# A change to a kernel

A Trainium2 kernel in raw Bass. Each change is traced through the code before it is run; then its result is given, and at the end why.

## The inputs

From the reference program:

~~~python
kernel_name = 'mk_vit_tower_cls_d1_tok_img1024_r4_459782'
~~~

The reference program's inputs, by name, type and shape:

~~~text
x: float32 [16, 96, 96, 3]
cls_tok: float32 [1, 1, 256]
L0_tok_W_proj: float32 [256, 768]
L0_tok_b_proj: float32 [256]
L0_tok_pos_emb: float32 [36, 256]
L0_attn_W_qkv: float32 [256, 768]
L0_attn_b_qkv: float32 [768]
L0_attn_W_out: float32 [256, 256]
L0_attn_b_out: float32 [256]
L0_ffn_w_red: float32 [256, 16]
L0_ffn_wg: float32 [8, 16]
L0_ffn_w1: float32 [8, 256, 1024]
L0_ffn_b1: float32 [8, 1024]
L0_ffn_w2: float32 [8, 1024, 256]
L0_ffn_b2: float32 [8, 256]
~~~

## The kernel

This version passes the check below. Parts that the changes do not touch are left out, as marked.

~~~python
from contextlib import ExitStack
import numpy as np
import concourse.bass as bass
from concourse import mybir
ALU = mybir.AluOpType
ACT = mybir.ActivationFunctionType
F32 = mybir.dt.float32
BF16 = mybir.dt.bfloat16
U32 = mybir.dt.uint32
I32 = mybir.dt.int32
AX = mybir.AxisListType
B, PATCHES, D, HEADS, DH = 16, 36, 256, 16, 16
S = PATCHES + 1
T = B * S
P = 128
NT = -(-T // P)
TP = NT * P
TAIL = T - (NT - 1) * P
PD = 768
KE = PD // P
KD = D // P
HH = HEADS // KD
HS = HH * S
PAIRS = B // 2
UNITS = PAIRS * KD
ROW_B = 64
ROWS = ROW_B + S
GH = 3
CH = -(-HH // GH)
GS = GH * S
VW = DH + 1
VI = HEADS * VW
E, F = 8, 1024
FT = F // P
SLOTS = E * P
OVF = (T + E * (P - 1)) // P - E
RING = 4
EPS = 1e-5
FAR = 4096.0
NOROW = 1024
_F = {}
# ... lines 42 to 47 left out
NF = _at
_B = {}
# ... lines 50 to 53 left out
NB = _at
PROJ_AT = {2 * (-(-min(P * (j + 1), T) // (2 * S)) - 1) + 1 + 4: j for j in range(NT)}
STEPS = max(PROJ_AT) + 4
def constants():
    cf = np.zeros((P, NF), np.float32)
    p = np.arange(P)
    def put(name, v):
        a, b = _F[name]
        cf[:, a:b] = v
# ... lines 63 to 76 left out
    def putb(name, v):
        a, b = _B[name]
        cb[:, a:b] = v
    putb("ident", np.eye(P)[:, :ROW_B])
    causal = np.where(np.arange(S)[None] <= p[:, None], 0.0, -1e30)
    putb("causal", np.tile(causal, (1, HH)))
    putb("ones", 1.0)
    putb("before", p[:, None] < p[None])
    putb("token", np.stack([tok // 8, tok % 8, np.ones_like(tok)], -1).reshape(P, -1))
    sel = np.zeros((S + 1, TP), np.float32)
    t = np.arange(T)
    sel[t % S, t] = 1.0
    sel[S, t] = t % S > 0
    return cf, cb.astype(np.dtype("bfloat16")), sel
def vit_tower(nc, embed_in, table, w_qkv, b_qk, b_v, w_out, b_out, wg, w_red_t, w1, b1, w2, b2,
              cf_d, cb_d, sel_d, out):
    ctx = ExitStack()
    with ctx:
        def sb(name, shape, dt=F32):
            return ctx.enter_context(nc.sbuf_tensor(name, shape, dt))
        def sem(name):
            return ctx.enter_context(nc.semaphore(name))
        hz_d = nc.dram_tensor("hz_scratch", [TP, 2 * D], F32, kind="Internal").ap()
        cf = sb("cf", [P, NF])
        cb = sb("cb", [P, NB], BF16)
        def C(name):
            a, b = _F[name]
            return cf[:, a:b]
        def CB(name):
            a, b = _B[name]
            return cb[:, a:b]
        ident = C("ident")
        sel = sb("sel", [S + 1, TP])
        tab = sb("tab", [S + 1, D])
        wqkv = sb("wqkv", [P, KD, 3 * D])
        wout = sb("wout", [P, KD, D])
        bqk = sb("bqk", [P, 2 * KD])
# ... lines 114 to 126 left out
        G = sb("G", [P, KD, E])
        early = sb("early", [P, KE * (TP + D)])
        emb = early[:, :].rearrange("p (k n) -> p k n", k=KE)
        vbd = early[0:GS, 0:B * VI + VW]
        h = sb("h", [P, NT, D])
        xnt = sb("xnt", [P, KD, TP])
# ... lines 133 to 152 left out
        hz = sb("hz", [P, NT, 2 * D])
# ... lines 154 to 174 left out
        NTILE = E + OVF
# ... lines 176 to 194 left out
        def late(n):
            at[0] += n
            return early[:, at[0] - n:at[0]]
        rows = late(RING * 2 * D).rearrange("p (r n) -> p r n", r=RING)
        gt = late(2 * FT * P).rearrange("p (b f n) -> p b f n", b=2, f=FT)
        xt = late(2 * KD * P).rearrange("p (b k n) -> p b k n", b=2, k=KD)
        yout = late(2 * D).rearrange("p (b n) -> p b n", b=2)
        ysum = sb("ysum", [P, 2, D])
        w1s = sb("w1s", [P, RING, KD, F])
        w2s = sb("w2s", [P, RING, FT, D])
        thrice = [w[:, RING - 1, :, :].rearrange("p a b -> p (a b)")[:, 0:B * GS] for w in (w1s, w2s)]
        ps = ctx.enter_context(nc.psum_tensor("ps", [P, 8, 512], F32))
        BS, BP, BO, BV, BZ = 0, 2, 4, 6, 7
        cum = ps[:, 5, 64:64 + NT * E].rearrange("p (j e) -> p j e", e=E)
        cntp = ps[:, 5, 112:112 + E]
        lgp = [ps[:, bank, 320:320 + NT * E].rearrange("p (j e) -> p j e", e=E) for bank in (BZ, BV)]
        EARLY = 2
        infp = ps[:, 4, 128:128 + 6 * (E + OVF)].rearrange("p (t c) -> p t c", c=6)
        names = """loaded_sel loaded_tab loaded_cf loaded_cb loaded_wqkv loaded_wout loaded_bqk
            loaded_bv loaded_bout loaded_b1 loaded_b2 loaded_wg loaded_wred
            embedded h_saved veps_ready rstd_ready xn_ready xnt_ps xnt_ready thrice_ready
            wg_sq wg_norm wgn_ready wgnt_ps wgnt_ready g_ps g_ready bqs_ready
            qk_ps k_ready q_ready kbd_dve kbd_act v_zeroed v_ps v_ready pads_ready
            scores_ps shifted_ready probs_ready probst_ps probst_ready o_ps o_ready ot_ps ot_ready
            hb_ready proj_ps veps2_ready rstd2_ready h2_ready z_ready zt_ps zt_ready logits_ps
            hz_stored hot_ready low_ready elow_ready cum_ps info_ready place_ready info_ps slots_ready
            xt_ps xt_ready hidden_ps gelu_ready y_ps y_ready
            meta_ready oplace_ready oinfo_ps oslots_ready
            dve_chain""".split()
        q = {n: sem(n) for n in names}
        loaded_emb = [sem(f"loaded_emb{k}") for k in range(KE)]
        loaded_w = [sem(f"loaded_w{r}") for r in range(RING)]
        scattered = [sem(f"scattered{b}") for b in range(2)]
        gathered = [sem(f"gathered{r}") for r in range(RING)]
        block = ctx.enter_context(nc.Block())
        def used_columns(ap):
            return ap.rearrange("p (a s) -> p a s", a=2)[:, :, 0:S]
        def tile_of(t):
            b1t = b1s[:, t, :] if t < E else b1o[:, t - E, :]
            b2t = b2s[:, t, :] if t < E else b2o[:, t - E, :]
            return t % RING, b1t, b2t
        @block.sync
        def _(sp):
            for k in range(KE):
                sp.dma_start(emb[:, k, :], embed_in[k]).then_inc(loaded_emb[k], 16)
            sp.dma_start(wqkv[:, :, :], w_qkv.rearrange("(k p) n -> p k n", p=P)).then_inc(q["loaded_wqkv"], 16)
            sp.dma_start(wout[:, :, :], w_out.rearrange("(k p) n -> p k n", p=P)).then_inc(q["loaded_wout"], 16)
            def load_expert(t):
                r = t % RING
                if t >= RING:
                    sp.wait_ge(q["y_ps"], t - RING + 1)
                sp.dma_start(w1s[:, r, :, :], w1[t].rearrange("(k p) f -> p k f", p=P)).then_inc(loaded_w[r], 16)
                sp.dma_start(w2s[:, r, :, :], w2[t].rearrange("(k p) d -> p k d", p=P)).then_inc(loaded_w[r], 16)
            for t in range(RING - 1):
                load_expert(t)
            for j in range(NT):
                if j == 2:
                    sp.wait_ge(q["v_ps"], PAIRS)
                    load_expert(RING - 1)
                sp.wait_ge(q["z_ready"], j + 1)
                sp.dma_start(hz_d[j * P:(j + 1) * P, :], hz[:, j, :]).then_inc(q["hz_stored"], 16)
            for t in range(RING, E):
                load_expert(t)
            sp.wait_ge(q["meta_ready"], 1)
            n = sp.value_load(meta[0:1, OVF:OVF + 1], min_val=0, max_val=OVF)
            for i in range(OVF):
                with sp.If(n > i):
                    e = sp.value_load(meta[0:1, i:i + 1], min_val=0, max_val=E - 1)
                    r = (E + i) % RING
                    sp.wait_ge(q["y_ps"], E + i - RING + 1)
                    sp.dma_start(w1s[:, r, :, :],
                                 w1[bass.ds(e, 1)].rearrange("o (k p) f -> p (o k) f", p=P)).then_inc(loaded_w[r], 16)
                    sp.dma_start(w2s[:, r, :, :],
                                 w2[bass.ds(e, 1)].rearrange("o (k p) d -> p (o k) d", p=P)).then_inc(loaded_w[r], 16)
                    sp.dma_start(b1o[:, i, :],
                                 b1[bass.ds(e, 1)].rearrange("o p f -> p (o f)")).then_inc(loaded_w[r], 16)
                    sp.dma_start(b2o[:, i, :], b2[bass.ds(e, 1)].partition_broadcast(P).rearrange("p o d -> p (o d)"))\
                      .then_inc(loaded_w[r], 16)
            for b in range(2):
                sp.wait_ge(scattered[b], 16 * E // 2)
        @block.scalar
        def _(act):
# ... lines 277 to 281 left out
            act.dma_start(cb[:, :], cb_d).then_inc(q["loaded_cb"], 16)
            act.dma_start(bqk[:, :], b_qk).then_inc(q["loaded_bqk"], 16)
            act.dma_start(bv[:, :], b_v).then_inc(q["loaded_bv"], 16)
            act.dma_start(bout[:, :], b_out.partition_broadcast(P)).then_inc(q["loaded_bout"], 16)
            act.dma_start(b1s[:, :, :], b1.rearrange("e p f -> p e f")).then_inc(q["loaded_b1"], 16)
            act.dma_start(b2s[:, :, :], b2.partition_broadcast(P)).then_inc(q["loaded_b2"], 16)
            for j in range(NT):
                act.wait_ge(q["embedded"], j + 1)
                nc.scalar.activation(h[:, j, :], ps[:, j, 0:D], ACT.Copy).then_inc(q["h_saved"], 1)
            for j in range(NT):
                act.wait_ge(q["xnt_ps"], j + 1)
                nc.scalar.activation(xnt[:, :, j * P:(j + 1) * P],
                                     ps[:, 5 + 2 * (j % 2), 0:KD * P].rearrange("p (k n) -> p k n", k=KD),
                                     ACT.Copy).then_inc(q["xnt_ready"], 1)
            act.wait_ge(q["xnt_ready"], NT)
            for k in range(KD):
                nc.scalar.activation(thrice[k].rearrange("p (b r s) -> p b r s", r=GH, s=S),
                                     xnt[:, k, 0:T].rearrange("p (b s) -> p b s", s=S).unsqueeze(2)
                                     .to_broadcast([P, B, GH, S]), ACT.Copy).then_inc(q["thrice_ready"], 1)
            act.wait_ge(q["bqs_ready"], 1)
            act.wait_ge(q["pads_ready"], 1)
            for c in range(KD):
                act.wait_ge(q["qk_ps"], KD + c + 1)
                nc.scalar.activation(qt[:, c, 0:T].rearrange("p (a n) -> p a n", a=2),
                                     ps[:, 2 + 2 * c:4 + 2 * c, 0:T // 2],
                                     ACT.Identity, bias=bqs[:, c:c + 1], scale=DH ** -0.5).then_inc(q["q_ready"], 1)
            act.wait_ge(q["k_ready"], 2)
            act.wait_ge(q["loaded_cf"], 16)
            for hd in range(5, HH):
                nc.scalar.activation(kbd[:, 1, :, hd, :], kt[:, 1, :].rearrange("p (b s) -> p b s", s=S), ACT.Copy,
                                     scale=C("kmask")[:, hd:hd + 1]).then_inc(q["kbd_act"], 1)
            act.wait_ge(q["loaded_bv"], 16)
            zj = 0
            for i in range(STEPS):
# ... lines 316 to 320 left out
                if 0 <= i - 1 < UNITS:
                    u = i - 1
                    act.wait_ge(q["probst_ps"], u + 1)
                    if u >= 2:
                        act.wait_ge(q["o_ps"], u - 1)
                    nc.scalar.activation(probst[:, u % 2, :], ps[0:GS, BP + u % 2, 0:CH * ROWS], ACT.Copy)\
                        .then_inc(q["probst_ready"], 1)
                if 0 <= i - 3 < UNITS:
# ... lines 329 to 334 left out
                if i - 2 in PROJ_AT:
# ... lines 336 to 339 left out
                    nc.scalar.activation(zt[:, j % 2, :, :],
                                         ps[:, BZ, 0:KD * P].rearrange("p (k n) -> p k n", k=KD),
                                         ACT.Copy).then_inc(q["zt_ready"], 1)
            act.wait_ge(q["low_ready"], 1)
            nc.scalar.activation(elow[:, :, :], low[:, :, :], ACT.Exp).then_inc(q["elow_ready"], 1)
            act.wait_ge(q["loaded_b1"], 16)
            def gelu(t):
                b1t = tile_of(t)[1]
                if t >= 2:
                    act.wait_ge(q["y_ps"], t - 1)
                for f in range(FT):
                    if f % 4 == 0:
                        act.wait_ge(q["hidden_ps"], 2 * t + f // 4 + 1)
                    nc.scalar.activation(gt[:, t % 2, f, :],
                                         ps[:, 2 * (t % 2) + f // 4, (f % 4) * P:(f % 4 + 1) * P],
                                         ACT.Gelu, bias=b1t[:, f:f + 1]).then_inc(q["gelu_ready"], 1)
# ... lines 356 to 359 left out
            for i in range(OVF):
                with act.If(n > i):
                    act.wait_ge(loaded_w[i % RING], 32 * 2 + 64)
                    gelu(E + i)
        @block.tensor
        def _(pe):
            pe.wait_ge(q["wgn_ready"], 1)
            nc.tensor.transpose(ps[0:16, BZ, 0:E], wgn[:, :], ident[0:E, 0:E]).then_inc(q["wgnt_ps"], 1)
            pe.wait_ge(q["wgnt_ready"], 1)
            pe.wait_ge(q["loaded_wred"], 16)
            for k in range(KD):
                m = nc.tensor.matmul(ps[:, BZ, 16 + k * E:16 + (k + 1) * E], wredt[:, k * P:(k + 1) * P], wgnt[:, :],
                                     start=True, stop=True)
            m.then_inc(q["g_ps"], 1)
# ... lines 374 to 376 left out
            for j in range(NT):
                nc.tensor.matmul(ps[:, j, 0:D], sel[:, j * P:(j + 1) * P], tab[:, :], start=True, stop=False)
            def embed(k, j):
                return nc.tensor.matmul(ps[:, j, 0:D], emb[:, k, j * P:(j + 1) * P], emb[:, k, TP:TP + D],
                                        start=False, stop=(k == KE - 1))
            for k in range(KE - 3):
# ... lines 383 to 387 left out
            for j in range(NT):
                for k in range(KE - 3, KE):
                    m = embed(k, j)
                m.then_inc(q["embedded"], 1)
            def turn_normalised(j):
                pe.wait_ge(q["xn_ready"], j + 1)
                if j >= 2:
                    pe.wait_ge(q["xnt_ready"], j - 1)
                for k in range(KD):
                    m = nc.tensor.transpose(ps[:, 5 + 2 * (j % 2), k * P:(k + 1) * P], xn[:, j, k * P:(k + 1) * P], ident)
                m.then_inc(q["xnt_ps"], 1)
            HALF = T // 2
            for j in range(-(-HALF // P)):
                turn_normalised(j)
            pe.wait_ge(q["loaded_wqkv"], 16)
            pe.wait_ge(q["h_saved"], NT)
            pe.wait_ge(q["g_ready"], 1)
            pe.wait_ge(q["xnt_ready"], -(-HALF // P))
            for a in range(2):
                for n, (col, bank) in enumerate(((D, 0), (D + P, 6), (0, 2), (P, 4))):
                    for k in range(KD):
                        m = nc.tensor.matmul(ps[:, bank + a, 0:HALF], wqkv[:, k, col:col + P],
                                             xnt[:, k, a * HALF:(a + 1) * HALF], start=(k == 0), stop=(k == KD - 1))
                    if a:
                        m.then_inc(q["qk_ps"], 1)
                if a == 0:
                    for j in range(-(-HALF // P), NT):
                        turn_normalised(j)
                    pe.wait_ge(q["xnt_ready"], NT)
            def values(pair):
                if pair >= 1:
                    pe.wait_ge(q["v_ready"], pair)
                else:
                    pe.wait_ge(q["k_ready"], 2)
                    pe.wait_ge(q["thrice_ready"], KD)
                for a in range(2):
                    t0 = (2 * pair + a) * GS
                    for k in range(KD):
                        lhs = thrice[k][:, t0:t0 + GS]
                        m = nc.tensor.matmul(ps[0:GS, BV, a * D:(a + 1) * D], lhs, wqkv[:, k, 2 * D:3 * D],
                                             start=(k == 0), stop=(k == KD - 1))
                m.then_inc(q["v_ps"], 1)
            def scores(u):
                pair, c = u // 2, u % 2
                bank = BS + u % 2
                if u < 2:
                    pe.wait_ge(q["q_ready"], u + 1)
                    pe.wait_ge(q["kbd_dve"], (HH, HH + 5)[u])
                    if u:
                        pe.wait_ge(q["kbd_act"], HH - 5)
                else:
                    pe.wait_ge(q["shifted_ready"], u - 1)
                for a, w in ((0, ROW_B), (1, S)):
                    t0 = (2 * pair + a) * S
                    nc.tensor.matmul(ps[a * ROW_B:a * ROW_B + w, bank, 0:HS], qt[:, c, t0:t0 + w],
                                     kbd[:, c, 2 * pair + a, :, :].rearrange("p h s -> p (h s)"), start=True, stop=False)
                for a, w in ((0, ROW_B), (1, S)):
                    m = nc.tensor.matmul(ps[a * ROW_B:a * ROW_B + w, bank, 0:HS], CB("ident")[0:S, 0:w],
                                         CB("causal")[0:S, :], start=False, stop=True)
                m.then_inc(q["scores_ps"], 1)
            def transposed(u):
                pe.wait_ge(q["probs_ready"], u + 1)
                if u >= 2:
                    pe.wait_ge(q["probst_ready"], u - 1)
                for g in range(CH):
                    m = nc.tensor.transpose(ps[0:GS, BP + u % 2, g * ROWS:(g + 1) * ROWS],
                                            probs[:, u % 2, g * GS:(g + 1) * GS], ident[0:ROWS, 0:ROWS])
                m.then_inc(q["probst_ps"], 1)
            def attend(u):
                pair, c = u // 2, u % 2
                pe.wait_ge(q["probst_ready"], u + 1)
                pe.wait_ge(q["v_ready"], pair + 1)
                if u >= 2:
                    pe.wait_ge(q["ot_ready"], u - 1)
                for g in range(CH):
                    col = 2 * pair * VI + (c * HH + g * GH) * VW
                    rhs = early[0:GS, col:col + 2 * VI].rearrange("p (a n) -> p a n", a=2)[:, :, 0:GH * VW]
                    dst = ps[0:ROWS, BO + u % 2, 0:2 * CH * GH * VW].rearrange("p (a n) -> p a n", a=2)
                    m = nc.tensor.matmul(dst[:, :, g * GH * VW:(g + 1) * GH * VW],
                                         probst[:, u % 2, g * ROWS:(g + 1) * ROWS], rhs, start=True, stop=True)
                m.then_inc(q["o_ps"], 1)
            def turned(u):
                pe.wait_ge(q["o_ready"], u + 1)
                nc.tensor.transpose(ps[:, BO + u % 2, 320:320 + ROWS], o[:, u % 2, :], ident[0:ROWS, 0:ROWS])\
                    .then_inc(q["ot_ps"], 1)
            pe.wait_ge(q["loaded_cb"], 16)
            pe.wait_ge(q["pads_ready"], 1)
            values(0)
            for i in range(STEPS):
                if i < UNITS:
                    scores(i)
                    if i % 2 == 0 and i // 2 + 1 < PAIRS:
                        values(i // 2 + 1)
                if 0 <= i - 1 < UNITS:
                    transposed(i - 1)
                if 0 <= i - 2 < UNITS:
                    attend(i - 2)
                if 0 <= i - 3 < UNITS:
                    turned(i - 3)
                if i - 3 in PROJ_AT:
                    j = PROJ_AT[i - 3]
                    pe.wait_ge(q["zt_ready"], j + 1)
                    if j == EARLY:
                        pe.wait_ge(q["v_ready"], PAIRS)
                    for k in range(KD):
                        m = nc.tensor.matmul(lgp[j >= EARLY][:, j, :], zt[:, j % 2, k, :], G[:, k, :],
                                             start=(k == 0), stop=(k == KD - 1))
                    m.then_inc(q["logits_ps"], 1)
                if i - 2 in PROJ_AT:
                    j = PROJ_AT[i - 2]
                    pe.wait_ge(q["z_ready"], j + 1)
                    for k in range(KD):
                        m = nc.tensor.transpose(ps[:, BZ, k * P:(k + 1) * P],
                                                hz[:, j, D + k * P:D + (k + 1) * P], ident)
                    m.then_inc(q["zt_ps"], 1)
                if i in PROJ_AT:
                    j = PROJ_AT[i]
                    if j == 0:
                        pe.wait_ge(q["loaded_wout"], 16)
                    else:
                        pe.wait_ge(q["zt_ready"], j)
                    pe.wait_ge(q["ot_ready"], i - 3)
                    for k in range(KD):
                        m = nc.tensor.matmul(ps[:, BZ, 0:D], ot[:, k, j * P:(j + 1) * P], wout[:, k, :],
                                             start=(k == 0), stop=(k == KD - 1))
                    m.then_inc(q["proj_ps"], 1)
            pe.wait_ge(q["hot_ready"], 1)
            hot_flat = hotb[:, :, :].rearrange("p j e -> p (j e)")
            nc.tensor.matmul(cum.rearrange("p j e -> p (j e)"), CB("before"), hot_flat, start=True, stop=False)
            for i in range(NT - 1):
                m = nc.tensor.matmul(cum[:, i + 1:NT, :], CB("ones"),
                                     hotb[:, i, :].unsqueeze(1).to_broadcast([P, NT - 1 - i, E]),
                                     start=False, stop=(i == NT - 2))
# ... lines 521 to 523 left out
            def slot_info(t, c):
                for j in range(NT):
                    m = nc.tensor.matmul(infp[:, t, :], place[:, j, c:c + P], info[:, j, :],
                                         start=(j == 0), stop=(j == NT - 1))
                return m
# ... lines 529 to 534 left out
            def turn_rows(t):
                pe.wait_ge(gathered[t % RING], 16 * (t // RING + 1))
                if t >= 2:
                    pe.wait_ge(q["xt_ready"], t - 1)
                for k in range(KD):
                    m = nc.tensor.transpose(ps[:, 6 + t % 2, k * P:(k + 1) * P],
                                            rows[:, t % RING, D + k * P:D + (k + 1) * P], ident)
                m.then_inc(q["xt_ps"], 1)
            def hidden(t):
                r = t % RING
                pe.wait_ge(loaded_w[r], 32 * (t // RING + 1) + (32 if t >= E else 0))
                pe.wait_ge(q["xt_ready"], t + 1)
                if t >= 2:
# ... lines 548 to 555 left out
            def down(t):
                r = t % RING
                if t >= 2:
                    pe.wait_ge(q["y_ready"], t - 1)
                for f in range(FT):
                    pe.wait_ge(q["gelu_ready"], FT * t + f + 1)
                    m = nc.tensor.matmul(ps[:, 4 + t % 2, 0:D], gt[:, t % 2, f, :], w2s[:, r, f, :],
                                         start=(f == 0), stop=(f == FT - 1))
                m.then_inc(q["y_ps"], 1)
# ... lines 565 to 587 left out
        def _(dve):
            chain = [0]
            def link(ins):
                chain[0] += 1
                ins.then_inc(q["dve_chain"], 1)
                dve.wait_ge(q["dve_chain"], chain[0])
            V = nc.vector
# ... lines 595 to 599 left out
            link(V.reciprocal(wgv[:, 3:4], wgv[:, 2:3]))
            V.tensor_scalar(wgn[:, :], wgs[:, :], wgv[:, 3:4], None, ALU.mult).then_inc(q["wgn_ready"], 1)
            dve.wait_ge(q["loaded_bqk"], 16)
            V.tensor_scalar(bqs[:, :], bqk[:, 0:KD], DH ** -0.5, None, ALU.mult).then_inc(q["bqs_ready"], 1)
            def norm_stats(src, st, m, ve, j, signal):
                link(V.bn_stats(st[:, j, :], src))
                link(V.bn_aggr(m[:, j, :], st[:, j, :]))
                V.tensor_scalar(ve[:, j:j + 1], m[:, j, 1:2], EPS, None, ALU.add).then_inc(signal, 1)
            def norm_apply(dst, src, m, rs, j):
                return V.tensor_scalar(dst, src, m[:, j, 0:1], rs[:, j:j + 1], ALU.subtract, ALU.mult)
            dve.wait_ge(q["wgnt_ps"], 1)
            V.tensor_copy(wgnt[:, :], ps[0:16, BZ, 0:E]).then_inc(q["wgnt_ready"], 1)
# ... lines 612 to 614 left out
            for j in range(NT + 1):
                if j < NT:
                    dve.wait_ge(q["h_saved"], j + 1)
                    norm_stats(h[:, j, :], stats, mv, veps, j, q["veps_ready"])
                if j:
                    dve.wait_ge(q["rstd_ready"], j)
                    norm_apply(xn[:, j - 1, :], h[:, j - 1, :], mv, rstd, j - 1).then_inc(q["xn_ready"], 1)
            for c in range(KD):
                dve.wait_ge(q["qk_ps"], c + 1)
                V.tensor_scalar(kt[:, c, :].rearrange("p (a n) -> p a n", a=2), ps[:, 6 * c:6 * c + 2, 0:T // 2],
                                bqk[:, KD + c:KD + c + 1], None, ALU.add).then_inc(q["k_ready"], 1)
                dve.wait_ge(q["k_ready"], c + 1)
                for hd in range(HH if c == 0 else 5):
                    V.tensor_scalar(kbd[:, c, :, hd, :], kt[:, c, :].rearrange("p (b s) -> p b s", s=S),
                                    C("kmask")[:, hd:hd + 1], None, ALU.mult).then_inc(q["kbd_dve"], 1)
            def values(pair):
                if pair == 0:
                    dve.wait_ge(q["v_zeroed"], 2)
                dve.wait_ge(q["v_ps"], pair + 1)
                V.tensor_tensor(
                    vbd[:, 2 * pair * VI:2 * (pair + 1) * VI].rearrange("p (h w) -> p h w", w=VW)[:, :, 0:DH],
                    ps[0:GS, BV, :].rearrange("p (h w) -> p h w", w=DH),
                    C("vmask")[0:GS, :].unsqueeze(2).to_broadcast([GS, 2 * HEADS, DH]), ALU.mult).then_inc(q["v_ready"], 1)
            values(0)
            for i in range(STEPS):
                if i < UNITS:
                    s3 = ps[0:ROWS, BS + i % 2, 0:HS].rearrange("p (h s) -> p h s", s=S)
                    dve.wait_ge(q["scores_ps"], i + 1)
                    link(V.tensor_reduce(negmax[:, i % 2, :], s3, AX.X, ALU.max, negate=True))
                    if i >= 2:
                        dve.wait_ge(q["probs_ready"], i - 1)
                    V.tensor_tensor(shifted[:, i % 2, :].rearrange("p (h s) -> p h s", s=S), s3,
                                    negmax[:, i % 2, :].unsqueeze(2).to_broadcast([ROWS, HH, S]), ALU.add)\
                        .then_inc(q["shifted_ready"], 1)
                    if i % 2 == 0 and i // 2 + 1 < PAIRS:
                        values(i // 2 + 1)
                if 0 <= i - 2 < UNITS:
                    u = i - 2
                    o4 = ps[0:ROWS, BO + u % 2, 0:2 * CH * GH * VW].rearrange("p (a h w) -> p a h w", a=2, w=VW)
                    dve.wait_ge(q["o_ps"], u + 1)
                    link(V.reciprocal(rsum[:, u % 2, :], o4[:, 0, 0:HH, DH:VW].rearrange("p h w -> p (h w)")))
                    if u >= 2:
                        dve.wait_ge(q["ot_ps"], u - 1)
                    for a, (r0, r1) in enumerate(((0, ROW_B), (ROW_B, ROWS))):
                        m = V.tensor_tensor(o[r0:r1, u % 2, :].rearrange("p (h w) -> p h w", w=DH),
                                            o4[r0:r1, a, 0:HH, 0:DH],
                                            rsum[r0:r1, u % 2, :].unsqueeze(2).to_broadcast([r1 - r0, HH, DH]), ALU.mult)
                        if a == 0:
                            link(m)
                    m.then_inc(q["o_ready"], 1)
                if i in PROJ_AT:
                    j = PROJ_AT[i]
                    dve.wait_ge(q["proj_ps"], j + 1)
                    dve.wait_ge(q["hb_ready"], j + 1)
                    V.tensor_tensor(hz[:, j, 0:D], ps[:, BZ, 0:D], h[:, j, :], ALU.add).then_inc(q["h2_ready"], 1)
                    dve.wait_ge(q["h2_ready"], j + 1)
                    norm_stats(hz[:, j, 0:D], stats2, mv2, veps2, j, q["veps2_ready"])
                if i - 1 in PROJ_AT:
                    j = PROJ_AT[i - 1]
                    dve.wait_ge(q["rstd2_ready"], j + 1)
                    norm_apply(hz[:, j, D:2 * D], hz[:, j, 0:D], mv2, rstd2, j).then_inc(q["z_ready"], 1)
            over_e = lambda ap: ap.unsqueeze(2).to_broadcast([P, NT, E])
            over_j = lambda ap: ap.unsqueeze(1).to_broadcast([P, NT, E])
            dve.wait_ge(q["logits_ps"], NT)
            V.tensor_copy(lg[:, 0:EARLY, :], lgp[0][:, 0:EARLY, :])
# ... lines 680 to 684 left out
            link(V.tensor_tensor(cand[:, :, :], over_j(C("revidx")), over_e(best[:, :]), ALU.is_equal))
            V.tensor_tensor(hotb[:, :, :], cand[:, :, :], over_e(C("valid")), ALU.mult).then_inc(q["hot_ready"], 1)
            V.tensor_tensor(hot[:, :, :], cand[:, :, :], over_e(C("valid")), ALU.mult)
            link(V.tensor_tensor(low[:, :, :], lg[:, :, :], over_e(lmax[:, :]), ALU.subtract))
# ... lines 689 to 697 left out
            def places(c0, c1):
                for j in range(NT):
                    m = V.tensor_scalar(place[:, j, c0:c1], C("iota")[:, c0:c1], key[:, j:j + 1], None, ALU.is_equal)
                m.then_inc(q["place_ready"], 1)
# ... lines 702 to 710 left out
            V.tensor_copy(info[:, :, 5], rem[:, 1, :]).then_inc(q["info_ready"], 1)
            def slots(t0, t1, signal):
                link(V.tensor_copy(inf[:, t0:t1, :], infp[:, t0:t1, :]))
                V.scalar_tensor_tensor(rowf[:, t0:t1], inf[:, t0:t1, 0], 8.0, inf[:, t0:t1, 1], ALU.mult, ALU.add)
                V.tensor_scalar(skip[:, t0:t1], inf[:, t0:t1, 2], -float(NOROW), float(NOROW), ALU.mult, ALU.add)
                link(V.tensor_tensor(sc2[:, t0:t1], inf[:, t0:t1, 3], inf[:, t0:t1, 4], ALU.add))
                V.tensor_tensor(slotscore[:, t0:t1], sc2[:, t0:t1], inf[:, t0:t1, 5], ALU.add)
                link(V.tensor_tensor(srowu[:, t0:t1], rowf[:, t0:t1], skip[:, t0:t1], ALU.add))
                V.tensor_copy(growu[:, t0:t1], rowf[:, t0:t1]).then_inc(signal, 1)
            dve.wait_ge(q["info_ps"], 1)
            slots(0, 2, q["slots_ready"])
# ... lines 722 to 743 left out
            def rows_turned(t):
                dve.wait_ge(q["xt_ps"], t + 1)
                if t >= 2:
                    dve.wait_ge(q["hidden_ps"], 2 * (t - 1))
                V.tensor_copy(xt[:, t % 2, :, :],
                              ps[:, 6 + t % 2, 0:D].rearrange("p (k n) -> p k n", k=KD))\
                    .then_inc(q["xt_ready"], 1)
            def result(t):
                b2t = tile_of(t)[2]
                dve.wait_ge(q["y_ps"], t + 1)
                c = V.tensor_tensor(ysum[:, t % 2, :], ps[:, 4 + t % 2, 0:D], b2t, ALU.add)
                link(c)
                if t >= 2:
                    dve.wait_ge(scattered[t % 2], 16 * (t // 2))
                V.scalar_tensor_tensor(yout[:, t % 2, :], ysum[:, t % 2, :], slotscore[:, t:t + 1],
                                       rows[:, t % RING, 0:D], ALU.mult, ALU.add).then_inc(q["y_ready"], 1)
            dve.wait_ge(q["loaded_b2"], 16)
            rows_turned(0)
# ... lines 762 to 782 left out
        def _(pool):
            pool.memset(qt[:, :, T:TP], 0.0)
            pool.memset(ot[:, :, T:TP], 0.0)
            pool.memset(probs[:, :, HS:(HH + 1) * S], 0.0).then_inc(q["pads_ready"], 1)
            pool.wait_ge(q["loaded_cf"], 16)
            pool.wait_ge(q["wg_sq"], 1)
            pool.tensor_tensor(wgv[:, 1:2], wgv[:, 0:1], C("pow")[0:E, 1:2], ALU.pow).then_inc(q["wg_norm"], 1)
            for j in range(NT):
                pool.wait_ge(q["veps_ready"], j + 1)
                pool.tensor_tensor(rstd[:, j:j + 1], veps[:, j:j + 1], C("pow")[:, 0:1], ALU.pow)\
                    .then_inc(q["rstd_ready"], 1)
            pool.memset(vbd, 0.0).then_inc(q["v_zeroed"], 1)
            pool.wait_ge(q["v_zeroed"], 1)
            pool.tensor_copy(
                vbd[:, 0:B * VI].rearrange("p (a h w) -> p a h w", a=B // 2, w=VW)[:, :, :, DH],
                C("vmask")[0:GS, :].unsqueeze(1).to_broadcast([GS, B // 2, 2 * HEADS])).then_inc(q["v_zeroed"], 1)
            pool.wait_ge(q["loaded_bout"], 16)
            for j in range(NT):
                pool.wait_ge(q["xn_ready"], j + 1)
                pool.tensor_tensor(h[:, j, :], h[:, j, :], bout[:, :], ALU.add).then_inc(q["hb_ready"], 1)
            for j in range(NT):
                pool.wait_ge(q["veps2_ready"], j + 1)
                pool.tensor_tensor(rstd2[:, j:j + 1], veps2[:, j:j + 1], C("pow")[:, 0:1], ALU.pow)\
                    .then_inc(q["rstd2_ready"], 1)
            def gather(t):
                pool.indirect_dma_start(rows[:, t % RING, :], None, hz_d,
                                        bass.IndirectOffsetOnAxis(growu[:, t:t + 1], 0)).then_inc(gathered[t % RING], 16)
            def scatter(t):
                pool.wait_ge(q["y_ready"], t + 1)
                pool.indirect_dma_start(out, bass.IndirectOffsetOnAxis(srowu[:, t:t + 1], 0), yout[:, t % 2, :], None,
                                        bounds_check=T - 1, oob_is_err=False).then_inc(scattered[t % 2], 16)
            pool.wait_ge(q["hz_stored"], 16 * NT)
            for t in range(RING):
                pool.wait_ge(q["slots_ready"], 1 if t < 2 else 2)
                gather(t)
            for t in range(E):
                scatter(t)
                if t + RING < E:
                    gather(t + RING)
            pool.wait_ge(q["meta_ready"], 1)
            n = pool.value_load(meta[0:1, OVF:OVF + 1], min_val=0, max_val=OVF)
            with pool.If(n > 0):
                pool.wait_ge(q["oslots_ready"], 1)
                pool.nop()
            for i in range(OVF):
                with pool.If(n > i):
                    gather(E + i)
                    scatter(E + i)
                    pool.wait_ge(scattered[i % 2], 16 * ((E + i) // 2 + 1))
_OUT = ((B, S, D), "float32")
def kernel(**inputs):
# ... lines 834 to 863 left out
    args = [nc.dram_tensor(n, v.shape, mybir.dt.from_np(v.dtype), kind="ExternalInput").ap() for n, v in arrays.items()]
    out = nc.dram_tensor("out", [T, D], F32, kind="ExternalOutput").ap()
# ... lines 866 to 869 left out
~~~

## The check

Each version is built for the chip and then run in the instruction-level simulator with its race detector on. The run must end, and the outputs must be finite and agree with the reference within bounds. A version can fail by a data race, a semaphore race, a deadlock, NaN or inf, wrong values, a read of memory that it has not written, or a refusal by the build. The simulator fills memory that was never written with NaN and refuses most reads of bytes that still belong to an earlier tile.

## Change 1, to the kernel above

~~~diff
--- before.py
+++ after.py
@@ -97,6 +97,7 @@
         def sem(name):
             return ctx.enter_context(nc.semaphore(name))
         hz_d = nc.dram_tensor("hz_scratch", [TP, 2 * D], F32, kind="Internal").ap()
+        v_d = nc.dram_tensor("v_scratch", [TP, D], F32, kind="Internal").ap()
         cf = sb("cf", [P, NF])
         cb = sb("cb", [P, NB], BF16)
         def C(name):
@@ -202,7 +203,9 @@
         ysum = sb("ysum", [P, 2, D])
         w1s = sb("w1s", [P, RING, KD, F])
         w2s = sb("w2s", [P, RING, FT, D])
-        thrice = [w[:, RING - 1, :, :].rearrange("p a b -> p (a b)")[:, 0:B * GS] for w in (w1s, w2s)]
+        vrow = hz[:, :, 0:D]
+        v3 = [w[0:GS, RING - 1, :, :].rearrange("p a b -> p (a b)").rearrange("p (b d) -> p b d", d=D)
+              for w in (w1s, w2s)]
         ps = ctx.enter_context(nc.psum_tensor("ps", [P, 8, 512], F32))
         BS, BP, BO, BV, BZ = 0, 2, 4, 6, 7
         cum = ps[:, 5, 64:64 + NT * E].rearrange("p (j e) -> p j e", e=E)
@@ -212,9 +215,9 @@
         infp = ps[:, 4, 128:128 + 6 * (E + OVF)].rearrange("p (t c) -> p t c", c=6)
         names = """loaded_sel loaded_tab loaded_cf loaded_cb loaded_wqkv loaded_wout loaded_bqk
             loaded_bv loaded_bout loaded_b1 loaded_b2 loaded_wg loaded_wred
-            embedded h_saved veps_ready rstd_ready xn_ready xnt_ps xnt_ready thrice_ready
+            embedded h_saved veps_ready rstd_ready xn_ready xnt_ps xnt_ready vrow_ps vrow_ready vrow_stored
             wg_sq wg_norm wgn_ready wgnt_ps wgnt_ready g_ps g_ready bqs_ready
-            qk_ps k_ready q_ready kbd_dve kbd_act v_zeroed v_ps v_ready pads_ready
+            qk_ps k_ready q_ready kbd_dve kbd_act v_zeroed v_ready pads_ready
             scores_ps shifted_ready probs_ready probst_ps probst_ready o_ps o_ready ot_ps ot_ready
             hb_ready proj_ps veps2_ready rstd2_ready h2_ready z_ready zt_ps zt_ready logits_ps
             hz_stored hot_ready low_ready elow_ready cum_ps info_ready place_ready info_ps slots_ready
@@ -223,9 +226,12 @@
             dve_chain""".split()
         q = {n: sem(n) for n in names}
         loaded_emb = [sem(f"loaded_emb{k}") for k in range(KE)]
+        loaded_v = [sem(f"loaded_v{g}") for g in range(2)]
         loaded_w = [sem(f"loaded_w{r}") for r in range(RING)]
         scattered = [sem(f"scattered{b}") for b in range(2)]
         gathered = [sem(f"gathered{r}") for r in range(RING)]
+        HALF_T = -(-(T // 2) // P)
+        VALUES = ((0, 2, 6), (2, 3, 3), (3, 5, 3))
         block = ctx.enter_context(nc.Block())
         def used_columns(ap):
             return ap.rearrange("p (a s) -> p a s", a=2)[:, :, 0:S]
@@ -245,11 +251,21 @@
                     sp.wait_ge(q["y_ps"], t - RING + 1)
                 sp.dma_start(w1s[:, r, :, :], w1[t].rearrange("(k p) f -> p k f", p=P)).then_inc(loaded_w[r], 16)
                 sp.dma_start(w2s[:, r, :, :], w2[t].rearrange("(k p) d -> p k d", p=P)).then_inc(loaded_w[r], 16)
-            for t in range(RING - 1):
-                load_expert(t)
+            load_expert(0)
+            load_expert(1)
+            for g, (j0, j1) in enumerate(((0, HALF_T), (HALF_T, NT))):
+                sp.wait_ge(q["vrow_ready"], j1)
+                sp.dma_start(v_d[j0 * P:j1 * P, :].rearrange("(j p) d -> p j d", p=P), vrow[:, j0:j1, :])\
+                  .then_inc(q["vrow_stored"], 16)
+                sp.wait_ge(q["vrow_stored"], 16 * (g + 1))
+                b0, b1_ = g * B // 2, (g + 1) * B // 2
+                for r in range(GH):
+                    sp.dma_start(v3[g][r * S:(r + 1) * S, :, :],
+                                 v_d[b0 * S:b1_ * S, :].rearrange("(b s) d -> s b d", s=S)).then_inc(loaded_v[g], 16)
+            load_expert(2)
             for j in range(NT):
                 if j == 2:
-                    sp.wait_ge(q["v_ps"], PAIRS)
+                    sp.wait_ge(q["v_ready"], PAIRS)
                     load_expert(RING - 1)
                 sp.wait_ge(q["z_ready"], j + 1)
                 sp.dma_start(hz_d[j * P:(j + 1) * P, :], hz[:, j, :]).then_inc(q["hz_stored"], 16)
@@ -288,16 +304,18 @@
             for j in range(NT):
                 act.wait_ge(q["embedded"], j + 1)
                 nc.scalar.activation(h[:, j, :], ps[:, j, 0:D], ACT.Copy).then_inc(q["h_saved"], 1)
-            for j in range(NT):
-                act.wait_ge(q["xnt_ps"], j + 1)
-                nc.scalar.activation(xnt[:, :, j * P:(j + 1) * P],
-                                     ps[:, 5 + 2 * (j % 2), 0:KD * P].rearrange("p (k n) -> p k n", k=KD),
-                                     ACT.Copy).then_inc(q["xnt_ready"], 1)
-            act.wait_ge(q["xnt_ready"], NT)
-            for k in range(KD):
-                nc.scalar.activation(thrice[k].rearrange("p (b r s) -> p b r s", r=GH, s=S),
-                                     xnt[:, k, 0:T].rearrange("p (b s) -> p b s", s=S).unsqueeze(2)
-                                     .to_broadcast([P, B, GH, S]), ACT.Copy).then_inc(q["thrice_ready"], 1)
+            for j0, j1 in ((0, HALF_T), (HALF_T, NT)):
+                for j in range(j0, j1):
+                    act.wait_ge(q["xnt_ps"], j + 1)
+                    nc.scalar.activation(xnt[:, :, j * P:(j + 1) * P],
+                                         ps[:, 5 + 2 * (j % 2), 0:KD * P].rearrange("p (k n) -> p k n", k=KD),
+                                         ACT.Copy).then_inc(q["xnt_ready"], 1)
+                for v0, v1, bank in VALUES:
+                    if j0 < v1 <= j1:
+                        act.wait_ge(q["vrow_ps"], v1)
+                        nc.scalar.activation(vrow[:, v0:v1, :],
+                                             ps[:, bank, 0:(v1 - v0) * D].rearrange("p (j d) -> p j d", d=D),
+                                             ACT.Copy).then_inc(q["vrow_ready"], v1 - v0)
             act.wait_ge(q["bqs_ready"], 1)
             act.wait_ge(q["pads_ready"], 1)
             for c in range(KD):
@@ -396,42 +414,44 @@
                 for k in range(KD):
                     m = nc.tensor.transpose(ps[:, 5 + 2 * (j % 2), k * P:(k + 1) * P], xn[:, j, k * P:(k + 1) * P], ident)
                 m.then_inc(q["xnt_ps"], 1)
+            def value_rows(j):
+                pe.wait_ge(q["xnt_ready"], j + 1)
+                if j == HALF_T:
+                    pe.wait_ge(q["vrow_ready"], HALF_T)
+                v0, _, bank = next(v for v in VALUES if v[0] <= j < v[1])
+                for k in range(KD):
+                    m = nc.tensor.matmul(ps[:, bank, (j - v0) * D:(j - v0 + 1) * D], xnt[:, k, j * P:(j + 1) * P], wqkv[:, k, 2 * D:3 * D],
+                                         start=(k == 0), stop=(k == KD - 1))
+                m.then_inc(q["vrow_ps"], 1)
             HALF = T // 2
-            for j in range(-(-HALF // P)):
+            for j in range(HALF_T):
                 turn_normalised(j)
             pe.wait_ge(q["loaded_wqkv"], 16)
             pe.wait_ge(q["h_saved"], NT)
             pe.wait_ge(q["g_ready"], 1)
-            pe.wait_ge(q["xnt_ready"], -(-HALF // P))
+            for j in range(HALF_T):
+                value_rows(j)
             for a in range(2):
                 for n, (col, bank) in enumerate(((D, 0), (D + P, 6), (0, 2), (P, 4))):
+                    if a == 0 and n == 1:
+                        pe.wait_ge(q["vrow_ready"], 2)
+                    if a == 1 and n == 2:
+                        pe.wait_ge(q["vrow_ready"], NT)
                     for k in range(KD):
                         m = nc.tensor.matmul(ps[:, bank + a, 0:HALF], wqkv[:, k, col:col + P],
                                              xnt[:, k, a * HALF:(a + 1) * HALF], start=(k == 0), stop=(k == KD - 1))
                     if a:
                         m.then_inc(q["qk_ps"], 1)
                 if a == 0:
-                    for j in range(-(-HALF // P), NT):
+                    for j in range(HALF_T, NT):
                         turn_normalised(j)
-                    pe.wait_ge(q["xnt_ready"], NT)
-            def values(pair):
-                if pair >= 1:
-                    pe.wait_ge(q["v_ready"], pair)
-                else:
-                    pe.wait_ge(q["k_ready"], 2)
-                    pe.wait_ge(q["thrice_ready"], KD)
-                for a in range(2):
-                    t0 = (2 * pair + a) * GS
-                    for k in range(KD):
-                        lhs = thrice[k][:, t0:t0 + GS]
-                        m = nc.tensor.matmul(ps[0:GS, BV, a * D:(a + 1) * D], lhs, wqkv[:, k, 2 * D:3 * D],
-                                             start=(k == 0), stop=(k == KD - 1))
-                m.then_inc(q["v_ps"], 1)
+                    for j in range(HALF_T, NT):
+                        value_rows(j)
             def scores(u):
                 pair, c = u // 2, u % 2
                 bank = BS + u % 2
                 if u < 2:
-                    pe.wait_ge(q["q_ready"], u + 1)
+                    pe.wait_ge(q["q_ready"], KD)
                     pe.wait_ge(q["kbd_dve"], (HH, HH + 5)[u])
                     if u:
                         pe.wait_ge(q["kbd_act"], HH - 5)
@@ -472,12 +492,9 @@
                     .then_inc(q["ot_ps"], 1)
             pe.wait_ge(q["loaded_cb"], 16)
             pe.wait_ge(q["pads_ready"], 1)
-            values(0)
             for i in range(STEPS):
                 if i < UNITS:
                     scores(i)
-                    if i % 2 == 0 and i // 2 + 1 < PAIRS:
-                        values(i // 2 + 1)
                 if 0 <= i - 1 < UNITS:
                     transposed(i - 1)
                 if 0 <= i - 2 < UNITS:
@@ -487,8 +504,6 @@
                 if i - 3 in PROJ_AT:
                     j = PROJ_AT[i - 3]
                     pe.wait_ge(q["zt_ready"], j + 1)
-                    if j == EARLY:
-                        pe.wait_ge(q["v_ready"], PAIRS)
                     for k in range(KD):
                         m = nc.tensor.matmul(lgp[j >= EARLY][:, j, :], zt[:, j % 2, k, :], G[:, k, :],
                                              start=(k == 0), stop=(k == KD - 1))
@@ -627,15 +642,6 @@
                 for hd in range(HH if c == 0 else 5):
                     V.tensor_scalar(kbd[:, c, :, hd, :], kt[:, c, :].rearrange("p (b s) -> p b s", s=S),
                                     C("kmask")[:, hd:hd + 1], None, ALU.mult).then_inc(q["kbd_dve"], 1)
-            def values(pair):
-                if pair == 0:
-                    dve.wait_ge(q["v_zeroed"], 2)
-                dve.wait_ge(q["v_ps"], pair + 1)
-                V.tensor_tensor(
-                    vbd[:, 2 * pair * VI:2 * (pair + 1) * VI].rearrange("p (h w) -> p h w", w=VW)[:, :, 0:DH],
-                    ps[0:GS, BV, :].rearrange("p (h w) -> p h w", w=DH),
-                    C("vmask")[0:GS, :].unsqueeze(2).to_broadcast([GS, 2 * HEADS, DH]), ALU.mult).then_inc(q["v_ready"], 1)
-            values(0)
             for i in range(STEPS):
                 if i < UNITS:
                     s3 = ps[0:ROWS, BS + i % 2, 0:HS].rearrange("p (h s) -> p h s", s=S)
@@ -646,8 +652,6 @@
                     V.tensor_tensor(shifted[:, i % 2, :].rearrange("p (h s) -> p h s", s=S), s3,
                                     negmax[:, i % 2, :].unsqueeze(2).to_broadcast([ROWS, HH, S]), ALU.add)\
                         .then_inc(q["shifted_ready"], 1)
-                    if i % 2 == 0 and i // 2 + 1 < PAIRS:
-                        values(i // 2 + 1)
                 if 0 <= i - 2 < UNITS:
                     u = i - 2
                     o4 = ps[0:ROWS, BO + u % 2, 0:2 * CH * GH * VW].rearrange("p (a h w) -> p a h w", a=2, w=VW)
@@ -796,6 +800,13 @@
             pool.tensor_copy(
                 vbd[:, 0:B * VI].rearrange("p (a h w) -> p a h w", a=B // 2, w=VW)[:, :, :, DH],
                 C("vmask")[0:GS, :].unsqueeze(1).to_broadcast([GS, B // 2, 2 * HEADS])).then_inc(q["v_zeroed"], 1)
+            pool.wait_ge(q["v_zeroed"], 2)
+            for pair in range(PAIRS):
+                pool.wait_ge(loaded_v[pair // (PAIRS // 2)], 16 * GH)
+                pool.tensor_tensor(
+                    vbd[:, 2 * pair * VI:2 * (pair + 1) * VI].rearrange("p (h w) -> p h w", w=VW)[:, :, 0:DH],
+                    v3[pair // (PAIRS // 2)][:, 2 * (pair % (PAIRS // 2)):2 * (pair % (PAIRS // 2)) + 2, :].rearrange("p a (h w) -> p (a h) w", w=DH),
+                    C("vmask")[0:GS, :].unsqueeze(2).to_broadcast([GS, 2 * HEADS, DH]), ALU.mult).then_inc(q["v_ready"], 1)
             pool.wait_ge(q["loaded_bout"], 16)
             for j in range(NT):
                 pool.wait_ge(q["xn_ready"], j + 1)
~~~

### Trace

1. Hunks in order, with T=592, NT=5, TP=640, HALF_T=3, GS=111, PAIRS=8.
- `v_d`: new DRAM scratch [640,256].
- `thrice` goes. `vrow` = `hz[:, :, 0:D]`, and `v3` = partitions 0:111 of slot 3 of `w1s`/`w2s`.
- Names: `thrice_ready` and `v_ps` out; `vrow_ps`, `vrow_ready`, `vrow_stored`, `loaded_v[2]` in; `VALUES`.
- SP: stores `vrow` to `v_d` and loads `v3` three times per group; expert 2 moves later; the expert 3 load waits on `v_ready`.
- ACT: copies of banks 6 and 3 to `vrow` replace the `thrice` copies.
- PE: `value_rows` in banks 6 and 3, with new waits; `values` removed; `scores` waits for `q_ready` KD; the EARLY wait is removed.
- DVE: `values` removed. Pool: the eight masked multiplies into `vbd` are added.

2. Shapes of `v3`. A slot of `w1s` is KD*F = 2048 floats per partition, and of `w2s` FT*D = 2048. Split by d=256, each gives b=8, so both are [111,8,256]. The loads write partitions 0:37, 37:74, 74:111 from `v_d[b0*S:b1_*S]`, which is 296 rows seen as [37,8,256]. Rows are 0:296 for g=0 and 296:592 for g=1. Shapes agree, and partitions come only from dim 0 on the SBUF side. One load is 37*8 = 296 runs, far below 65,535.

3. Are those DRAM rows written first? Group 0 stores tiles 0..2, rows 0:384, which covers 0:296. Group 1 stores rows 384:640, and its loads also need 296:384 from group 0. Each store is followed by `sp.wait_ge(q["vrow_stored"], 16 * (g + 1))`, and the second store is issued only after the first wait. The Trainium skill's DMA page says that queue order does not order two DMAs while a full completion count does, and every load sits behind such a count. The three loads per `loaded_v[g]` have one consumer value, 48, which needs all three in full. No other DMA uses that semaphore.

4. ACT loop. For (0,3): `0 < 2 <= 3` and `0 < 3 <= 3` hold, giving waits `vrow_ps` 2 and 3 and increments 2 and 1. For (3,5): `3 < 2` and `3 < 3` fail, and `3 < 5 <= 5` gives wait 5 and increment 2. `vrow_ready` steps 2, 3, 5. SP waits 3 and 5; PE waits 2, 3, 5. All are reached. An increment of 2 on an activation is unusual: the overview speaks of compute semaphores moving by 1. `then_inc` takes the amount as an argument, and no printed refusal rests on 2. It remains a small doubt.

5. PSUM banks on PE. `value_rows(0)` and `(1)` write bank 6 columns 0:256 and 256:512; `(2)` writes bank 3 columns 0:256. Embedding used banks 0..4, and `pe.wait_ge(q["h_saved"], NT)` precedes. In bank 6, the second group's `start=True` clears bits over the bank, but the first group is already finished and its data stays. The same holds for tiles 3 and 4 in bank 3.

6. Could PE write a bank that ACT reads? Pass a=0, n=1 writes bank 6 after `vrow_ready` 2. `value_rows(3)` rewrites bank 3 after `vrow_ready` 3, the copy of tile 2. Pass a=1, n=2 writes bank 3 after `vrow_ready` NT. Pass a=1, n=1 writes bank 7 and n=3 bank 5, where transposes 3 and 4 landed; the removed `xnt_ready` NT wait is replaced by `value_rows(4)` waiting for `xnt_ready` 5. In pass a=0, columns 0:296 of `xnt` need tiles 0..2, covered by `value_rows(2)` waiting for 3. Closed at each bank.

7. Waits lost with `values`. PE's `k_ready` 2 protected banks 6 and 7. Is bank 7 now written by a projection while DVE reads it for `kt`? The first projection, at i=7, follows `scores(1)`, which waits for `kbd_dve` HH+5 = 13. DVE issues those last five after `dve.wait_ge(q["k_ready"], c + 1)` with c=1. So both `kt` reads are over. The late logits in bank 6 come later still, and nothing else uses that bank in the loop, so the EARLY wait has no reader left to guard. `attend` enters banks 4 and 5 after `q_ready` 2, now waited for in `scores(0)`; `transposed` enters 2 and 3 behind the same wait.

8. `vbd` on Pool. Memset gives `v_zeroed` 1, the column copy 2, then `pool.wait_ge(q["v_zeroed"], 2)`. The multiplies write columns 0:DH of each head; the copy wrote column DH. The operand `v3[...][:, 2q:2q+2, :]` becomes [111,32,16], and `a` and `h` merge since 16*16=256. Mask and output are [111,32,16]. Everything is SBUF, so GpSimd may read it. Pair 0 takes b 0,1 of group 0; pair 3 takes 6,7; pair 4 takes 0,1 of group 1; pair 7 takes 6,7. Partition r*37+s holds token s in each copy, the order that `thrice` gave. Values match the former product.

9. `hz` reuse. DVE writes `hz[:, j, 0:D]` at steps 7, 11, 15, 17, 19. Could the store DMA still be reading? The j=0 projection waits for `ot_ready` 4, hence `attend` of unit 3, `v_ready` 2, `loaded_v[0]` 48, which SP issued after `vrow_stored` 16: tiles 0..2 have been read. At j=3, `ot_ready` 14 covers unit 13, pair 6, `v_ready` 7, so `loaded_v[1]` and `vrow_stored` 32. Tiles 3 and 4 are free by then. Views of `hz` in the lines left out cannot be seen.

10. Slot 3 reuse. The expert 3 load waits for `v_ready` PAIRS, now 8 Pool increments, each posted when a multiply has finished reading `v3`. Experts 0..2 use slots 0..2. Ordered.

11. Late tiles overlaying `early`: Pool's `vbd` writes lead through `v_ready`, `attend`, `ot_ready`, the projections and `z_ready` to `hz_stored`, which gathers wait for. DVE's later writes follow `logits_ps`. The same chain holds.

12. Deadlock? SP stalls at `vrow_ready` 3 before expert 2, but embeddings, `wqkv` and `wout` are already issued. That count needs PE, which needs `g_ready` and `xn_ready`, none from SP's later queue. Pool has posted all `rstd_ready` before its new waits. `hb_ready` now comes after the multiplies; DVE needs it first at step 7, and `loaded_v` needs nothing from DVE beyond `xn_ready`. No cycle. Semaphores total about 97, under the 256 on the core, of which some are reserved.

13. Printed uses of `v_ps` and `thrice_ready` are all gone; a use in the lines left out would be unseen. Padded `vrow` rows are stored but never loaded back.

14. No fault found. The riskiest new access is DVE's write of `hz[:, j, 0:D]` over the staged value rows; it is closed by `pool.wait_ge(loaded_v[...], 16 * GH)` behind `sp.wait_ge(q["vrow_stored"], 16 * (g + 1))`. The remaining doubts are the increment by 2 and unseen aliases. The forecast is a pass.

Verdict before the run: it passes the check (chance of passing: 86 in 100).

### Result

The version failed with a data race.

~~~text
RaceCondition: Single-core race (core 0)
READ(early) without proper synchronization with prior op WRITE(early) which is Pool instruction #18, but this READ is only synchronized with Pool instructions through #17.
Prior Instruction I-2194 :  PL TensorTensor wait:S[loaded_v0]>=48 out=[dt.float32@early_set+544:[[5376, 111], [17, 32], [1, 16]]] in=[dt.float32@w1s_set+6656:[[8192, 111], [1, 512]], dt.float32@cf_set+136:[[1284, 111], [1, 32], [0, 16]]] op=AluOpType.mult  update:S[v_ready]++1
Current Instruction I-739 :  PE Matmult out=[dt.float32@ps_set+2662:[[4096, 101], [153, 2], [1, 51]]] in=[dt.float32@early_set+238:[[5376, 111], [272, 2], [1, 51]], dt.float32@probst_set+505:[[606, 111], [1, 101]]] start_tensor_calc=True stop_tensor_calc=True tile_size=(128, 128) tile_position=(0, 0)  update:S[o_ps]++1
~~~

## Trying a fix

The READ is `attend(1)`: pair 0, c=1, g=2 gives column 136+102=238, with two runs of 51 spaced 272, 238:289 and 510:561. CH*GH is 9 for 8 heads, so the second run crosses column 544 into pair 1, which Pool instruction #18 writes from `early` offset 544. `pe.wait_ge(q["v_ready"], pair + 1)` orders only #17, pair 0's multiply. Formerly PE `values(2)`, issued before `attend(1)`, waited for `v_ready` 2; removing those PE calls exposed the overlap. The same overread occurs in every odd unit through pair 6. Odd units need the next pair's count; pair 7 spills into the memset pad and needs only 8. A wait in `attend` keeps the padded matmul shape; trimming the read would leave output columns needing separate treatment.

~~~diff
--- before.py
+++ after.py
@@ -477,5 +477,5 @@
                 pair, c = u // 2, u % 2
                 pe.wait_ge(q["probst_ready"], u + 1)
-                pe.wait_ge(q["v_ready"], pair + 1)
+                pe.wait_ge(q["v_ready"], min(pair + 1 + c, PAIRS))
                 if u >= 2:
                     pe.wait_ge(q["ot_ready"], u - 1)
~~~

Odd units now wait for 2 through 8, capped at PAIRS, covering every column their ninth head touches; even units stay inside their pair. The eight Pool multiplies increment in order and wait only for `loaded_v`, never for attention, so no cycle appears, even where unit 7 needs `loaded_v[1]`. The staged `hz` reuse and PSUM banks are otherwise ordered. The main risk is a second fault hidden by this early stop, perhaps in an unseen alias. Chance of passing: 88 in 100.

The patched version passed the check.

The run confirms that the higher count orders the overread; the patched version was not run on a chip. The patch removes the reported race, but `g` = 0 and 1 of odd units also wait. "wait only for `loaded_v`" is false: `pool.wait_ge(q["v_zeroed"], 2)` precedes them. Trimmed output columns would need no "separate treatment", since DVE reads `0:HH`.

## Why change 1 failed

The rule comes from the message: a read must be synchronized with every earlier write that it overlaps. In the passing kernel PE's `values(pair + 2)` supplied that order one step before `attend` of the odd unit; for pair 6, `scores(15)` waited for `shifted_ready` 14, issued by DVE after `values(7)`. On a chip (not run) the ninth head lands in PSUM columns that DVE does not read; by the code, only the checker objects.

The trace in hindsight. Step 7 went wrong. It is headed by the waits lost with `values`, but of the waits inside that function it treats only `k_ready` 2; the removed `pe.wait_ge(q["v_ready"], pair)` is not considered. Step 8 traced the writers of `vbd` by pair, and no step computed the columns of the reader `early[0:GS, col:col + 2 * VI]` with `[:, :, 0:GH * VW]`. The `+ VW` in `vbd = early[0:GS, 0:B * VI + VW]` was a printed sign that the last read runs past its pair.

Step 12's semaphore total is off: 77 names plus 18 listed ones make 95, not about 97, with no effect on the verdict. The same step says that `loaded_v` needs nothing from DVE beyond `xn_ready`; PE also waits for DVE's `wgn_ready` and `wgnt_ready` before it, but DVE posts both before its normalisation loop, so no cycle follows. Step 14's "No fault found" falls with step 7. The increment by 2 doubted in step 4 was not what the message reports, and the patched version keeps it and passed.

To carry over. When a change moves a producer to another engine and drops waits, compute the full column range of each consumer, the rounded-up last group included, and check that the remaining waits, direct or through another engine, cover every producer instruction in that range.
